# PSUM placement of the per-edge weight product in the `first_slots` phase

A Trainium2 kernel in raw Bass, reviewed for correctness before it was run.

## The reference

~~~python
import numpy as np
import jax
import jax.numpy as jnp
def _softmax(x, axis=-1):
    return jax.nn.softmax(x, axis=axis)
def _gelu(x):
    return jax.nn.gelu(x, approximate=True)
def _silu(x):
    return jax.nn.silu(x)
def _sigmoid(x):
    return jax.nn.sigmoid(x)
def _layernorm(x, axis=-1, eps=1e-05):
    m = jnp.mean(x, axis=axis, keepdims=True)
    v = jnp.var(x, axis=axis, keepdims=True)
    return (x - m) / jnp.sqrt(v + eps)
def _scatter_add(tgt, idx, src, axis=0):
    return tgt.at[idx].add(src)
def _segment_sum(src, seg, n):
    return jax.ops.segment_sum(src, seg, n)
kernel_name = 'mk_gnn_resnorm_d4_gnn_r64_f63da3'
def setup_inputs(seed: int=0):
    np.random.seed(seed)
    _w = jnp.asarray
    def _rec_inputs():
        import jax
        import jax.numpy as jnp
        _gk = jax.random.key(seed)
        x = -0.0003713 + 1 * jax.random.normal(jax.random.fold_in(_gk, 1), (50000, 128), jnp.float32)
        src = jax.random.randint(jax.random.fold_in(_gk, 2), (25000,), 0, 50000, jnp.int32)
        dst = jnp.minimum((50000 * jax.random.uniform(jax.random.fold_in(_gk, 3), (25000,)) ** 2.0).astype(jnp.int32), 49999)
        _o = jnp.argsort(dst, stable=True)
        src = src[_o]
        dst = dst[_o]
        edge_attr_64 = -5.16925e-05 + 1.00005 * jax.random.normal(jax.random.fold_in(_gk, 12), (25000, 64), jnp.float32)
        edge_weight = jax.random.uniform(jax.random.fold_in(_gk, 14), (25000,), jnp.float32, 0.0, 0.999999)
        return (x, src, dst, edge_attr_64, edge_weight)
    x, src, dst, edge_attr_64, edge_weight = _rec_inputs()
    def _L0_gnn_setup():
        import jax, jax.numpy as jnp
        import numpy as np
        N_NODES = 100000
        N_EDGES = 25000
        D_NODE = 128
        D_EDGE = 64
        HID = 128
        HEADS = 4
        N_LAYERS = 3
        LN_EPS = 1e-05
        NEG_SLOPE = 0.2
        def _layer_norm(x, g, b):
            mu = x.mean(-1, keepdims=True)
            var = ((x - mu) ** 2).mean(-1, keepdims=True)
            return (x - mu) * jax.lax.rsqrt(var + LN_EPS) * g + b
        def _gat(x, src, dst, ew, Wg, att_s, att_d, bias, n):
            h = (x @ Wg).reshape(n, HEADS, HID)
            a_s = jnp.einsum('nhc,hc->nh', h, att_s)
            a_d = jnp.einsum('nhc,hc->nh', h, att_d)
            logits = jax.nn.leaky_relu(a_s[src] + a_d[dst] + ew[:, None], NEG_SLOPE)
            m = jax.ops.segment_max(logits, dst, num_segments=n)
            ex = jnp.exp(logits - m[dst])
            denom = jax.ops.segment_sum(ex, dst, num_segments=n)
            alpha = ex / denom[dst]
            outs = []
            for hd in range(HEADS):
                msg = alpha[:, hd:hd + 1] * h[src, hd, :]
                outs.append(jax.ops.segment_sum(msg, dst, num_segments=n))
            return jnp.stack(outs, 1).mean(1) + bias
        key = jax.random.key(seed)
        ks = jax.random.split(key, 16)
        s = 0.05
        inp = {'node_features': jax.random.normal(ks[0], (N_NODES, D_NODE), jnp.float32), 'edge_index': jax.random.randint(ks[1], (2, N_EDGES), 0, N_NODES, jnp.int32), 'edge_attr': jax.random.normal(ks[2], (N_EDGES, D_EDGE), jnp.float32), 'W0': jax.random.normal(ks[3], (D_NODE, HID), jnp.float32) * s, 'b0': jnp.zeros((HID,), jnp.float32), 'We': jax.random.normal(ks[4], (N_LAYERS, D_EDGE, HID), jnp.float32) * s, 'be': jnp.zeros((N_LAYERS, HID), jnp.float32), 'Wg': jax.random.normal(ks[5], (N_LAYERS, HID, HEADS * HID), jnp.float32) * s, 'att_src': jax.random.normal(ks[6], (N_LAYERS, HEADS, HID), jnp.float32) * s, 'att_dst': jax.random.normal(ks[7], (N_LAYERS, HEADS, HID), jnp.float32) * s, 'bg': jnp.zeros((N_LAYERS, HID), jnp.float32), 'gamma': jnp.ones((N_LAYERS, HID), jnp.float32), 'beta': jnp.zeros((N_LAYERS, HID), jnp.float32)}
        return inp
    _L0_gnn_all = _L0_gnn_setup()
    _L0_gnn_in = {k: v for k, v in _L0_gnn_all.items() if k in ('W0', 'b0', 'We', 'be', 'Wg', 'att_src', 'att_dst', 'bg', 'gamma', 'beta')}
    del _L0_gnn_all
    def _L1_gnn_setup():
        import jax, jax.numpy as jnp
        import numpy as np
        N_NODES = 100000
        N_EDGES = 25000
        DIM = 128
        def _gcn_norm(edge_index, edge_weight, num_nodes, dtype):
            loop = jnp.arange(num_nodes, dtype=edge_index.dtype)
            row = jnp.concatenate([edge_index[0], loop])
            col = jnp.concatenate([edge_index[1], loop])
            w = jnp.concatenate([edge_weight, jnp.ones((num_nodes,), dtype=dtype)])
            deg = jax.ops.segment_sum(w, col, num_segments=num_nodes)
            dis = jnp.where(deg > 0, jax.lax.rsqrt(jnp.where(deg > 0, deg, 1.0)), 0.0)
            norm = dis[row] * w * dis[col]
            return (row, col, norm)
        key = jax.random.key(seed)
        ks = jax.random.split(key, 6)
        x = jax.random.normal(ks[0], (N_NODES, DIM), dtype=jnp.float32)
        edge_index = jax.random.randint(ks[1], (2, N_EDGES), 0, N_NODES, dtype=jnp.int64)
        edge_weight = jax.random.uniform(ks[2], (N_EDGES,), dtype=jnp.float32)
        s = 1.0 / np.sqrt(DIM)
        W1 = jax.random.normal(ks[3], (DIM, DIM), dtype=jnp.float32) * s
        b1 = jnp.zeros((DIM,), dtype=jnp.float32)
        W2 = jax.random.normal(ks[4], (DIM, DIM), dtype=jnp.float32) * s
        b2 = jnp.zeros((DIM,), dtype=jnp.float32)
        return {'x': x, 'edge_index': edge_index, 'edge_weight': edge_weight, 'W1': W1, 'b1': b1, 'W2': W2, 'b2': b2}
    _L1_gnn_all = _L1_gnn_setup()
    _L1_gnn_in = {k: v for k, v in _L1_gnn_all.items() if k in ('W1', 'b1', 'W2', 'b2')}
    del _L1_gnn_all
    def _L2_gnn_setup():
        import jax, jax.numpy as jnp
        import numpy as np
        N_NODES = 100000
        N_EDGES = 25000
        IN_CH = 128
        OUT_CH = 128
        def gcn_conv(x, edge_index, W, b):
            n = x.shape[0]
            loops = jnp.arange(n, dtype=edge_index.dtype)
            row = jnp.concatenate([edge_index[0], loops])
            col = jnp.concatenate([edge_index[1], loops])
            deg = jax.ops.segment_sum(jnp.ones_like(col, dtype=x.dtype), col, num_segments=n)
            dis = jnp.where(deg > 0, jax.lax.rsqrt(jnp.maximum(deg, 1e-12)), 0.0)
            norm = dis[row] * dis[col]
            xw = x @ W
            msgs = xw[row] * norm[:, None]
            out = jax.ops.segment_sum(msgs, col, num_segments=n)
            return out + b
        key = jax.random.key(seed)
        k1, k2, k3 = jax.random.split(key, 3)
        x = jax.random.normal(k1, (N_NODES, IN_CH), dtype=jnp.float32)
        edge_index = jax.random.randint(k2, (2, N_EDGES), 0, N_NODES, dtype=jnp.int64)
        W = jax.random.normal(k3, (IN_CH, OUT_CH), dtype=jnp.float32) * (1.0 / np.sqrt(IN_CH))
        b = jnp.zeros((OUT_CH,), dtype=jnp.float32)
        return {'x': x, 'edge_index': edge_index, 'W': W, 'b': b}
    _L2_gnn_all = _L2_gnn_setup()
    _L2_gnn_in = {k: v for k, v in _L2_gnn_all.items() if k in ('W', 'b')}
    del _L2_gnn_all
    def _L3_gnn_setup():
        import jax, jax.numpy as jnp
        import numpy as np
        N_NODES = 50000
        N_EDGES = 12500
        ENC_DIM = 128
        def _sage_layer(h, edge_src, edge_dst, W, b):
            n = h.shape[0]
            msg_sum = jax.ops.segment_sum(h[edge_src], edge_dst, num_segments=n)
            deg = jax.ops.segment_sum(jnp.ones_like(edge_dst, dtype=h.dtype), edge_dst, num_segments=n)
            m = msg_sum / jnp.maximum(deg, 1.0)[:, None]
            hc = jnp.concatenate([h, m], axis=1)
            return jax.nn.relu(hc @ W + b)
        key = jax.random.key(seed)
        k_h, k_s, k_d, k_w1, k_w2 = jax.random.split(key, 5)
        h = jax.random.normal(k_h, (N_NODES, ENC_DIM), dtype=jnp.float32)
        edge_src = jax.random.randint(k_s, (N_EDGES,), 0, N_NODES, dtype=jnp.int32)
        edge_dst = jax.random.randint(k_d, (N_EDGES,), 0, N_NODES, dtype=jnp.int32)
        scale = 1.0 / np.sqrt(2 * ENC_DIM)
        W1 = jax.random.normal(k_w1, (2 * ENC_DIM, ENC_DIM), dtype=jnp.float32) * scale
        b1 = jnp.zeros((ENC_DIM,), dtype=jnp.float32)
        W2 = jax.random.normal(k_w2, (2 * ENC_DIM, ENC_DIM), dtype=jnp.float32) * scale
        b2 = jnp.zeros((ENC_DIM,), dtype=jnp.float32)
        return {'h': h, 'edge_src': edge_src, 'edge_dst': edge_dst, 'W1': W1, 'b1': b1, 'W2': W2, 'b2': b2}
    _L3_gnn_all = _L3_gnn_setup()
    _L3_gnn_in = {k: v for k, v in _L3_gnn_all.items() if k in ('W1', 'b1', 'W2', 'b2')}
    del _L3_gnn_all
    return {'x': x, 'src': src, 'dst': dst, 'edge_attr_64': edge_attr_64, 'edge_weight': edge_weight, 'L0_gnn_W0': _L0_gnn_in['W0'], 'L0_gnn_b0': _L0_gnn_in['b0'], 'L0_gnn_We': _L0_gnn_in['We'], 'L0_gnn_be': _L0_gnn_in['be'], 'L0_gnn_Wg': _L0_gnn_in['Wg'], 'L0_gnn_att_src': _L0_gnn_in['att_src'], 'L0_gnn_att_dst': _L0_gnn_in['att_dst'], 'L0_gnn_bg': _L0_gnn_in['bg'], 'L0_gnn_gamma': _L0_gnn_in['gamma'], 'L0_gnn_beta': _L0_gnn_in['beta'], 'L1_gnn_W1': _L1_gnn_in['W1'], 'L1_gnn_b1': _L1_gnn_in['b1'], 'L1_gnn_W2': _L1_gnn_in['W2'], 'L1_gnn_b2': _L1_gnn_in['b2'], 'L2_gnn_W': _L2_gnn_in['W'], 'L2_gnn_b': _L2_gnn_in['b'], 'L3_gnn_W1': _L3_gnn_in['W1'], 'L3_gnn_b1': _L3_gnn_in['b1'], 'L3_gnn_W2': _L3_gnn_in['W2'], 'L3_gnn_b2': _L3_gnn_in['b2']}
def reference(x, src, dst, edge_attr_64, edge_weight, L0_gnn_W0, L0_gnn_b0, L0_gnn_We, L0_gnn_be, L0_gnn_Wg, L0_gnn_att_src, L0_gnn_att_dst, L0_gnn_bg, L0_gnn_gamma, L0_gnn_beta, L1_gnn_W1, L1_gnn_b1, L1_gnn_W2, L1_gnn_b2, L2_gnn_W, L2_gnn_b, L3_gnn_W1, L3_gnn_b1, L3_gnn_W2, L3_gnn_b2):
    import jax
    import jax.numpy as jnp
    def _L0_gnn_ref(node_features, edge_index, edge_attr, W0, b0, We, be, Wg, att_src, att_dst, bg, gamma, beta):
        import jax, jax.numpy as jnp
        import numpy as np
        N_NODES = 100000
        N_EDGES = 25000
        D_NODE = 128
        D_EDGE = 64
        HID = 128
        HEADS = 4
        N_LAYERS = 3
        LN_EPS = 1e-05
        NEG_SLOPE = 0.2
        def _layer_norm(x, g, b):
            mu = x.mean(-1, keepdims=True)
            var = ((x - mu) ** 2).mean(-1, keepdims=True)
            return (x - mu) * jax.lax.rsqrt(var + LN_EPS) * g + b
        def _gat(x, src, dst, ew, Wg, att_s, att_d, bias, n):
            h = (x @ Wg).reshape(n, HEADS, HID)
            a_s = jnp.einsum('nhc,hc->nh', h, att_s)
            a_d = jnp.einsum('nhc,hc->nh', h, att_d)
            logits = jax.nn.leaky_relu(a_s[src] + a_d[dst] + ew[:, None], NEG_SLOPE)
            m = jax.ops.segment_max(logits, dst, num_segments=n)
            ex = jnp.exp(logits - m[dst])
            denom = jax.ops.segment_sum(ex, dst, num_segments=n)
            alpha = ex / denom[dst]
            outs = []
            for hd in range(HEADS):
                msg = alpha[:, hd:hd + 1] * h[src, hd, :]
                outs.append(jax.ops.segment_sum(msg, dst, num_segments=n))
            return jnp.stack(outs, 1).mean(1) + bias
        n = node_features.shape[0]
        src, dst = (edge_index[0], edge_index[1])
        loop = jnp.arange(n, dtype=src.dtype)
        src_f = jnp.concatenate([src, loop])
        dst_f = jnp.concatenate([dst, loop])
        x = jax.nn.relu(node_features @ W0 + b0)
        for l in range(N_LAYERS):
            ew = (edge_attr @ We[l] + be[l]).mean(-1)
            ew_f = jnp.concatenate([ew, jnp.full((n,), ew.mean(), ew.dtype)])
            y = _gat(x, src_f, dst_f, ew_f, Wg[l], att_src[l], att_dst[l], bg[l], n)
            y = _layer_norm(y, gamma[l], beta[l])
            x = jax.nn.relu(x + y)
        return x
    def _L1_gnn_ref(x, edge_index, edge_weight, W1, b1, W2, b2):
        import jax, jax.numpy as jnp
        import numpy as np
        N_NODES = 100000
        N_EDGES = 25000
        DIM = 128
        def _gcn_norm(edge_index, edge_weight, num_nodes, dtype):
            loop = jnp.arange(num_nodes, dtype=edge_index.dtype)
            row = jnp.concatenate([edge_index[0], loop])
            col = jnp.concatenate([edge_index[1], loop])
            w = jnp.concatenate([edge_weight, jnp.ones((num_nodes,), dtype=dtype)])
            deg = jax.ops.segment_sum(w, col, num_segments=num_nodes)
            dis = jnp.where(deg > 0, jax.lax.rsqrt(jnp.where(deg > 0, deg, 1.0)), 0.0)
            norm = dis[row] * w * dis[col]
            return (row, col, norm)
        num_nodes = x.shape[0]
        row, col, norm = _gcn_norm(edge_index, edge_weight, num_nodes, x.dtype)
        def sgconv_relu(h, W, b):
            msg = h[row] * norm[:, None]
            agg = jax.ops.segment_sum(msg, col, num_segments=num_nodes)
            return jax.nn.relu(agg @ W.T + b)
        h = sgconv_relu(x, W1, b1)
        h = sgconv_relu(h, W2, b2)
        return h
    def _L2_gnn_ref(x, edge_index, W, b):
        import jax, jax.numpy as jnp
        import numpy as np
        N_NODES = 100000
        N_EDGES = 25000
        IN_CH = 128
        OUT_CH = 128
        def gcn_conv(x, edge_index, W, b):
            n = x.shape[0]
            loops = jnp.arange(n, dtype=edge_index.dtype)
            row = jnp.concatenate([edge_index[0], loops])
            col = jnp.concatenate([edge_index[1], loops])
            deg = jax.ops.segment_sum(jnp.ones_like(col, dtype=x.dtype), col, num_segments=n)
            dis = jnp.where(deg > 0, jax.lax.rsqrt(jnp.maximum(deg, 1e-12)), 0.0)
            norm = dis[row] * dis[col]
            xw = x @ W
            msgs = xw[row] * norm[:, None]
            out = jax.ops.segment_sum(msgs, col, num_segments=n)
            return out + b
        return jax.nn.relu(gcn_conv(x, edge_index, W, b))
    def _L3_gnn_ref(h, edge_src, edge_dst, W1, b1, W2, b2):
        import jax, jax.numpy as jnp
        import numpy as np
        N_NODES = 50000
        N_EDGES = 12500
        ENC_DIM = 128
        def _sage_layer(h, edge_src, edge_dst, W, b):
            n = h.shape[0]
            msg_sum = jax.ops.segment_sum(h[edge_src], edge_dst, num_segments=n)
            deg = jax.ops.segment_sum(jnp.ones_like(edge_dst, dtype=h.dtype), edge_dst, num_segments=n)
            m = msg_sum / jnp.maximum(deg, 1.0)[:, None]
            hc = jnp.concatenate([h, m], axis=1)
            return jax.nn.relu(hc @ W + b)
        h = _sage_layer(h, edge_src, edge_dst, W1, b1)
        h = _sage_layer(h, edge_src, edge_dst, W2, b2)
        return h
    edge_index = jnp.stack([src, dst])
    x = _layernorm(x + _L0_gnn_ref(x, edge_index, edge_attr_64, L0_gnn_W0, L0_gnn_b0, L0_gnn_We, L0_gnn_be, L0_gnn_Wg, L0_gnn_att_src, L0_gnn_att_dst, L0_gnn_bg, L0_gnn_gamma, L0_gnn_beta), axis=-1)
    x = _layernorm(x + _L1_gnn_ref(x, edge_index, edge_weight, L1_gnn_W1, L1_gnn_b1, L1_gnn_W2, L1_gnn_b2), axis=-1)
    x = _layernorm(x + _L2_gnn_ref(x, edge_index, L2_gnn_W, L2_gnn_b), axis=-1)
    x = _layernorm(x + _L3_gnn_ref(x, src, dst, L3_gnn_W1, L3_gnn_b1, L3_gnn_W2, L3_gnn_b2), axis=-1)
    return x
_drawn_inputs = setup_inputs
def setup_inputs(seed=0):
    import zlib
    import numpy as np
    out = dict(_drawn_inputs(seed))
    spreads = {'L0_gnn_b0': (0.0, 0.1),
     'L0_gnn_be': (0.0, 0.8),
     'L0_gnn_bg': (0.0, 0.1),
     'L0_gnn_gamma': (1.0, 0.2),
     'L0_gnn_beta': (0.0, 0.1),
     'L1_gnn_b1': (0.0, 0.1),
     'L1_gnn_b2': (0.0, 0.1),
     'L2_gnn_b': (0.0, 0.1),
     'L3_gnn_b1': (0.0, 0.1),
     'L3_gnn_b2': (0.0, 0.1)}
    factors = {'edge_attr_64': 8.0, 'L0_gnn_We': 8.0, 'L0_gnn_att_src': 6.964, 'L0_gnn_att_dst': 8.0}
    for name, (base, spread) in spreads.items():
        noise = np.random.default_rng([zlib.crc32(name.encode()), seed]).standard_normal(out[name].shape)
        drawn = base * np.exp(spread * noise) if base else spread * noise
        out[name] = jnp.asarray(drawn.astype(out[name].dtype))
    for name, factor in factors.items():
        out[name] = (out[name] * factor).astype(out[name].dtype)
    return out
~~~

## The kernel before

This version failed with a data race:

~~~text
PsumBankConflict: PSUM bank conflict (core 0): DVE READ(bank5) and the earlier PE WRITE(bank5) both use PSUM bank 5, partitions 0-31, and nothing orders them: the earlier instruction is PE instruction #2791 and engine DVE is only synchronized with PE instructions through #2783. Two engines may not access one 2048-byte PSUM bank within the same 32-partition quadrant at the same time, reads included and whether or not their bytes overlap (here partitions 0-127 on PE and 0-127 on DVE): the bank is one single-ported RAM per partition and the hardware does not arbitrate. On trn2 the NEFF runs to completion and NRT reports TRAINIUM_NC_ERROR_TYPE_PSUM_COLLISION (NRT_EXEC_COMPLETED_WITH_ERR, code 1004), a colliding read can return corrupted data and a colliding Activation or DVE write is mostly dropped; measured for every pairing of a PE write, an Activation read or write and a DVE read or write in one block, clean across quadrants and across banks. Order the two with a semaphore wait, or put them on different banks. (neuron-cc's scheduler fences such pairs, in a pass concourse does not run; Tile serializes the accesses to each PSUM bank.)
Prior Instruction I-6118 :  PE Matmult out=[dt.float32@bank5_set+73:[[512, 128], [1, 3]]] in=[dt.float32@w_edge_set:[[3, 64], [1, 3]], dt.float32@slot_ea1_set+384:[[512, 64], [1, 128]]] start_tensor_calc=True stop_tensor_calc=True tile_size=(64, 128) tile_position=(0, 0)  update:S[ew_made_4]++1
[cut]
~~~

Parts that the change does not touch are left out, as marked.

~~~python
from contextlib import ExitStack
import concourse.bass as bass
from concourse import mybir
F32 = mybir.dt.float32
I32 = mybir.dt.int32
ALU = mybir.AluOpType
ACT = mybir.ActivationFunctionType
AX = mybir.AxisListType
P = 128
D = 128
DE = 64
HEADS = 4
GB = 4
BIG = 1.0e6
FAR = 1.0e30
EPS = 1e-5
SLOPE = 0.2
ROW = 256
QUAD = P // GB
STEP = QUAD // HEADS
KEY, COEF, SELF, ALPHA = 2, 3, 6, 8
def sizes(n_nodes, n_edges):
# ... lines 23 to 63 left out
class Semaphores:
# ... lines 65 to 70 left out
    def __call__(self, name):
        self.held.append(self.nc.alloc_semaphore(name=f"{name}_{Semaphores.phases}"))
# ... lines 73 to 89 left out
def program(nc, io, n_nodes, n_edges):
# ... lines 91 to 95 left out
    with ctx:
        def sb(name, shape, dt=F32):
            return ctx.enter_context(nc.sbuf_tensor(name, shape, dt))
        whole = [nc.dram_tensor(f"table{n}", (n_rows, D), F32, kind="Internal").ap() for n in range(8)]
        tables = [Table(v[0:n_slots, :], v[n_slots:, :], v) for v in whole]
        final = Table(None, io["out"])
        state_t = [nc.dram_tensor(f"state_t{n}", (nb * P, GB * P), F32, kind="Internal").ap() for n in range(3)]
        delta_t = nc.dram_tensor("delta_t", (nb * P, GB * P), F32, kind="Internal").ap()
        picks = nc.dram_tensor("picks", (nb * P, GB * P), F32, kind="Internal").ap()
        picks_t = nc.dram_tensor("picks_t", (nb * P, GB * P), F32, kind="Internal").ap()
        tail_list = nc.dram_tensor("tail_list", (1, n_tiles), I32, kind="Internal").ap()
        edge_score = nc.dram_tensor("edge_score", (nb, GB * HEADS, P), F32, kind="Internal").ap()
        self_score = nc.dram_tensor("self_score", (nb, GB * HEADS, P), F32, kind="Internal").ap()
        row_map = nc.dram_tensor("row_map", (n_rows_nodes, 4), F32, kind="Internal").ap()
# ... lines 110 to 117 left out
        meta = sb("meta", [P, n_tiles, 12])
        w_edge = sb("w_edge", [DE, 3])
        be1 = sb("be1", [P, 3])
        ones = sb("ones", [P, P])
# ... lines 122 to 154 left out
        bank = [ctx.enter_context(nc.psum_tensor(f"bank{k}", [P, 512], F32)) for k in range(8)]
# ... lines 156 to 235 left out
        def edge_structure():
            with ExitStack() as c, Semaphores(nc) as sem:
                def s(name, shape, dt=F32):
                    return c.enter_context(nc.sbuf_tensor(name, shape, dt))
# ... lines 240 to 259 left out
                with nc.Block() as block:
# ... lines 261 to 324 left out
                    def _(dve):
# ... lines 326 to 406 left out
                        st(nc.vector.tensor_copy(parts(dst_row[:, :]), bank[7][:, 0:2 * rq].rearrange("p (j q) -> p j q", j=2)))
                        st(nc.vector.tensor_reduce(w_edge[:, :], wet[:, :, :], AX.X, ALU.add))
                        st(nc.vector.tensor_scalar(w_edge[:, :], w_edge[:, :], 1.0 / D, None, ALU.mult))
                        st(nc.vector.tensor_reduce(be1[:, :], bem[:, :, :], AX.X, ALU.add))
                        st(nc.vector.tensor_scalar(be1[:, :], be1[:, :], 1.0 / D, None, ALU.mult))
        def coefficients():
            with ExitStack() as c, Semaphores(nc) as sem:
                ew_sum = c.enter_context(nc.sbuf_tensor("ew_sum", [P, 4], F32))
# ... lines 415 to 458 left out
        def layer_weights(w_first, b_first, beta_col, bias):
            with ExitStack() as c, Semaphores(nc) as sem:
                def s(name, shape, dt=F32):
                    return c.enter_context(nc.sbuf_tensor(name, shape, dt))
# ... lines 463 to 541 left out
        def node_chain(w_first, b_first, beta_col, bias):
            n_batches = 2 * nb
            with ExitStack() as c, Semaphores(nc) as sem:
                def s(name, shape, dt=F32):
                    return c.enter_context(nc.sbuf_tensor(name, shape, dt))
# ... lines 547 to 567 left out
                placed, fetched = (ctx.enter_context(nc.semaphore(f"map_{what}")) for what in ("placed", "fetched"))
# ... lines 569 to 828 left out
                        def last_invert(b):
                            r = b.half
                            dve.wait_ge(z_dev, b.count(1, 1))
                            nc.vector.reciprocal(dev[3][r][:, :], dev[3][r][:, :]).then_inc(z_inverse, 1)
                        def last_shift(b):
                            r = b.half
                            dve.wait_ge(z_inverse, b.count(1, 1))
                            nc.vector.scalar_tensor_tensor(shift[r][:, :], stat[r][:, :, 0], -1.0, dev[3][r][:, :],
                                                           ALU.mult, ALU.mult).then_inc(z_scaled, 1)
                        def step(at):
                            b = at(9)
                            if b:
                                add_last(b)
                            b = at(4)
                            if b:
                                scale(0, b, rows[1][b.slot])
                            b = at(10)
                            if b:
                                last_invert(b)
                            b = at(9)
                            if b:
                                residual(b)
                            b = at(6)
                            if b:
                                invert(1, b)
                            b = at(10)
                            if b:
                                last_shift(b)
                            b = at(7)
                            if b:
                                relu_rows(1, b)
                            b = at(6)
                            if b:
                                scale(1, b, rows[2][b.slot])
                            b = at(8)
                            if b:
                                invert(2, b)
                            b = at(9)
                            if b:
                                moments(b)
                            b = at(2)
                            if b:
                                first_hidden(b)
                            b = at(8)
                            if b:
                                scale(2, b, z[b.half])
                            b = at(9)
                            if b:
                                aggregate(b)
                            b = at(4)
                            if b:
                                relu_rows(0, b)
                            b = at(3)
                            if b:
                                invert(0, b)
                        skewed(dve, n_batches, 10, step, 4)
        def first_slots(w_first, b_first, beta_col):
            with ExitStack() as c, Semaphores(nc) as sem:
                def pairs(name, shape=(P, GB * P)):
                    return [c.enter_context(nc.sbuf_tensor(f"{name}{r}", list(shape), F32)) for r in range(2)]
                def fours(name):
                    return [c.enter_context(nc.sbuf_tensor(f"{name}{r}", [P, GB * P], F32)) for r in range(4)]
                xt, hidden = pairs("slot_xt"), pairs("slot_hidden")
                ht, rows, pick, pick_t = (fours(n) for n in ("slot_ht", "slot_rows", "slot_pick", "slot_pick_t"))
                x = [c.enter_context(nc.sbuf_tensor(f"slot_x{r}", [P, GB, D], F32)) for r in range(4)]
                gathered = [ctx.enter_context(nc.semaphore(f"gathered_raw{r}")) for r in range(4)]
                scores, now_key = pairs("slot_scores", (P, P)), pairs("now_key", (P, GB))
                ea = [c.enter_context(nc.sbuf_tensor(f"slot_ea{r}", [DE, GB * P], F32)) for r in range(4)]
                x_turned, xt_made, h_made, hidden_made, ht_made, h_turned, rows_made = (sem(x) for x in (
                    "x_turned", "xt_made", "h_made", "hidden_made", "ht_made", "h_turned", "rows_made"))
                picks_turned, pick_t_made, tails_in, tails_out = (sem(x) for x in ("picks_turned", "pick_t_made", "tails_in", "tails_out"))
                sc_made, sc_out, key_read, pick_made, ew_made, ew_read, sp_pace = (sem(x) for x in (
                    "sc_made", "sc_out", "key_read", "pick_made", "ew_made", "ew_read", "sp_pace"))
                ea_in = [sem(f"ea_in{r}") for r in range(4)]
                stored, ht_stored, pick_stored, pick_t_stored = ([sem(f"{x}{r}") for r in range(4)] for x in (
                    "stored", "ht_stored", "pick_stored", "pick_t_stored"))
                sc_stored = [sem(f"sc_stored{r}") for r in range(2)]
                n_head = early_from[2] // GB
                with nc.Block() as block:
                    @block.sync
                    def _(sp):
                        sp.dma_start(tail_list, dst_row[P - 1:P, :]).then_inc(tails_in, 16)
                        sp.wait_ge(tails_in, 16)
                        for k in range(n_tails):
                            n = min(P, n_tiles - k * P)
                            sp.dma_start(tail_index[0:n, k:k + 1],
                                         tail_list[:, k * P:k * P + n].rearrange("a t -> t a")).then_inc(tails_out, 16)
                        def step(at):
                            b = at(0)
                            if b:
                                r = b.slot
                                hold(sp, ew_made, b.count(1, -3))
                                sp.sem_inc(sp_pace, 1)
                                v = io["ea_turned"].rearrange("(b f) e -> b f e", f=DE)[bass.ds(b.batch(), 1), :, :]
                                sp.dma_start(ea[r][:, :], v.rearrange("a f e -> (a f) e")).then_inc(ea_in[r], 16)
                            b = at(2)
                            if b:
                                r = b.slot
                                sp.wait_ge(pick_made, b.count(1, 1))
                                sp.sem_inc(sp_pace, 1)
                                sp.dma_start(turned_batch(picks, b), pick[r][:, :]).then_inc(pick_stored[r], 16)
                            b = at(3)
                            if b:
                                r = b.slot
                                sp.wait_ge(ht_made, b.count(1, 1))
                                sp.sem_inc(sp_pace, 1)
                                sp.dma_start(turned_batch(state_t[0], b), ht[r][:, :]).then_inc(ht_stored[r], 16)
                                sp.wait_ge(pick_t_made, b.count(1, 1))
                                sp.sem_inc(sp_pace, 1)
                                sp.dma_start(turned_batch(picks_t, b), pick_t[r][:, :]).then_inc(pick_t_stored[r], 16)
                            b = at(4)
                            if b:
                                r = b.slot
                                sp.wait_ge(rows_made, b.count(1, 1))
                                sp.sem_inc(sp_pace, 1)
                                sp.dma_start(batch_rows(tables[0].slots, b.batch()), rows[r][:, :]).then_inc(stored[r], 16)
                                sp.wait_ge(sc_out, b.count(1, 1))
                                sp.sem_inc(sp_pace, 1)
                                sp.dma_start(one_batch(self_score, b), scores[b.half][0:P:STEP, :]).then_inc(sc_stored[b.half], 16)
                        skewed(sp, nb, 4, step, 4)
                        for r in range(4):
                            for done in (stored, ht_stored, pick_stored, pick_t_stored):
                                sp.wait_ge(done[r], 16 * ((nb + 3 - r) // 4))
                        for r in range(2):
                            sp.wait_ge(sc_stored[r], 16 * ((nb + 1 - r) // 2))
                        sp.wait_ge(tails_out, 16 * n_tails)
                    @block.gpsimd
                    def _(pool):
                        for b in range(n_head, nb):
                            r = b % 4
                            if b > n_head + 3:
                                pool.wait_ge(x_turned, b - 3)
                            for g in range(GB):
                                t = b * GB + g
                                nc.gpsimd.indirect_dma_start(
                                    out=x[r][:, g, :], out_offset=None, in_=io["x"],
                                    in_offset=bass.IndirectOffsetOnAxis(ap=dst_node[:, t:t + 1], axis=0)).then_inc(gathered[r], 16)
                    @block.tensor
                    def _(pe):
                        pe.wait_ge(gathered_early, 16 * early_from[2])
                        def raw_rows(b):
                            if b.batch() < n_head:
                                return early_x[:, b.batch() * GB:(b.batch() + 1) * GB, :]
                            pe.wait_ge(gathered[b.slot], 64 * ((b.batch() - n_head) // 4 + 1))
                            return x[b.slot]
                        def edge_product(b):
                            pe.wait_ge(ea_in[b.slot], b.ring4(16))
                            hold(pe, ew_read, b.count(1, -1))
                            for g in range(GB):
                                at_g = b.half * 64 + 3 * g
                                ins = nc.tensor.matmul(bank[5][:, at_g:at_g + 3], ea[b.slot][:, g * P:(g + 1) * P], w_edge[:, :],
                                                       start=True, stop=True)
                            ins.then_inc(ew_made, 1)
                        def step(at):
                            b = at(0)
                            if b:
                                hold(pe, xt_made, b.count(1, 0))
                                rows_x = raw_rows(b)
                                for g in range(GB):
                                    ins = nc.tensor.transpose(bank[0][:, g * P:(g + 1) * P], rows_x[:, g, :], ident[:, :])
                                ins.then_inc(x_turned, 1)
                                edge_product(b)
                            b = at(1)
                            if b:
                                pe.wait_ge(xt_made, b.count(1, 1))
                                hold(pe, hidden_made, b.count(1, 0))
                                nc.tensor.matmul(bank[1][:, :], w_first[:, :], xt[b.half][:, :], start=True,
                                                 stop=True).then_inc(h_made, 1)
                                pe.wait_ge(pick_made, b.count(1, 1))
                                hold(pe, pick_t_made, b.count(1, 0))
                                for g in range(GB):
                                    ins = nc.tensor.transpose(bank[4][:, g * P:(g + 1) * P], pick[b.slot][:, g * P:(g + 1) * P], ident[:, :])
                                ins.then_inc(picks_turned, 1)
                            b = at(2)
                            if b:
                                pe.wait_ge(ht_made, b.count(1, 1))
                                hold(pe, rows_made, b.count(1, 0))
                                for g in range(GB):
                                    ins = nc.tensor.transpose(bank[2][:, g * P:(g + 1) * P], ht[b.slot][:, g * P:(g + 1) * P], ident[:, :])
                                ins.then_inc(h_turned, 1)
                                hold(pe, sc_out, b.count(1, 0))
                                for g in range(GB):
                                    ins = nc.tensor.matmul(bank[3][g * QUAD:(g + 1) * QUAD, 0:P], w_sum[:, 0, :],
                                                           ht[b.slot][:, g * P:(g + 1) * P], start=True, stop=True,
                                                           tile_position=(0, g * QUAD))
                                ins.then_inc(sc_made, 1)
                        skewed(pe, nb, 2, step, 64)
                    @block.scalar
                    def _(act):
                        def step(at):
                            b = at(0)
                            if b:
                                act.wait_ge(x_turned, b.count(1, 1))
                                hold(act, h_made, b.count(1, -1))
                                nc.scalar.copy(xt[b.half][:, :], bank[0][:, :]).then_inc(xt_made, 1)
                            b = at(1)
                            if b:
                                r = b.half
                                act.wait_ge(h_made, b.count(1, 1))
                                nc.scalar.activation(hidden[r][:, :], bank[1][:, :], ACT.Relu,
                                                     bias=b_first[:, 0:1]).then_inc(hidden_made, 1)
                                act.wait_ge(hidden_made, b.count(1, 1))
                                hold(act, sc_made, b.count(1, -1))
                                hold(act, ht_stored[b.slot], b.ring4(16, -16))
                                nc.scalar.activation(ht[b.slot][:, :], hidden[r][:, :], ACT.Identity,
                                                     bias=beta_col[:, 0:1]).then_inc(ht_made, 1)
                                act.wait_ge(picks_turned, b.count(1, 1))
                                hold(act, pick_t_stored[b.slot], b.ring4(16, -16))
                                nc.scalar.copy(pick_t[b.slot][:, :], bank[4][:, :]).then_inc(pick_t_made, 1)
                            b = at(2)
                            if b:
                                act.wait_ge(sc_made, b.count(1, 1))
                                hold(act, sc_stored[b.half], b.ring(16, -16))
                                nc.scalar.copy(scores[b.half][:, :], bank[3][:, 0:P]).then_inc(sc_out, 1)
                        skewed(act, nb, 2, step, 4)
                    @block.vector
                    def _(dve):
                        def step(at):
                            b = at(0)
                            if b:
                                r = b.half
                                t = bass.ds(b.batch() * GB, GB)
                                nc.vector.tensor_copy(now_key[r][:, :], meta[:, t, KEY]).then_inc(key_read, 1)
                                dve.wait_ge(key_read, b.count(1, 1))
                                hold(dve, pick_stored[b.slot], b.ring4(16, -16))
                                hold(dve, picks_turned, b.count(1, -1))
                                for k in range(GB):
                                    ins = nc.vector.tensor_scalar(pick[b.slot][:, k * P:(k + 1) * P], iota[:, :], now_key[r][:, k:k + 1],
                                                                  None, ALU.is_equal)
                                ins.then_inc(pick_made, 1)
                            b = at(2)
                            if b:
                                dve.wait_ge(h_turned, b.count(1, 1))
                                hold(dve, stored[b.slot], b.ring4(16, -16))
                                nc.vector.tensor_copy(rows[b.slot][:, :], bank[2][:, :]).then_inc(rows_made, 1)
                            b = at(0)
                            if b:
                                dve.wait_ge(ew_made, b.count(1, 1))
                                made = bank[5][:, b.half * 64:b.half * 64 + 3 * GB].rearrange("p (g k) -> p k g", k=3)
                                nc.vector.tensor_copy(ew[:, :, bass.ds(b.batch() * GB, GB)], made).then_inc(ew_read, 1)
                        skewed(dve, nb, 2, step, 4)
        def edge_scores(l, first, second, t_in, t_mid, t_out, start, end, solo=False):
            n_part, patch = end - start, l and not start
            with ExitStack() as c, Semaphores(nc) as sem:
                def s(name, shape, dt=F32):
                    return c.enter_context(nc.sbuf_tensor(f"{name}_s{l + 3 * solo}", shape, dt))
                def pairs(name, shape=(P, GB, D)):
                    return [s(f"{name}{r}", list(shape)) for r in range(2)]
                def fours(name):
                    return [s(f"{name}{r}", [P, GB, D]) for r in range(4)]
                src_got, own_rows, pick_t, dt = (fours(n) for n in ("src_got", "own_rows", "pick_t", "dt"))
                delta = pairs("delta")
                scores = pairs("scores", (P, P))
                halves = range(1 if solo else 2)
                x, z = ([fours(f"{n}{h}_") for h in halves] for n in ("x", "z"))
                xt = pairs("xt")
                w1, w2, b2 = s("w1", [P, D]), s("w2", [P, D]), s("b2", [P, GB * D])
                if first:
                    ht, mid, b1 = pairs("ht"), [fours(f"mid{h}_") for h in halves], s("b1", [P, 1])
                stat6, stat = s("stat6", [P, GB, 6]), pairs("stat", (P, GB, 2))
                dev, shift = pairs("dev", (P, GB)), pairs("shift", (P, GB))
                tails = [s(f"tails{k}", [P, D]) for k in range(n_tails)] if patch else []
                gathered = [ctx.enter_context(nc.semaphore(f"gathered{l + 3 * solo}_{r}")) for r in range(4)]
                tails_in = ctx.enter_context(nc.semaphore(f"tails_in{l + 3 * solo}"))
                spread_made, delta_made, d_turned, dt_made, sig_made, sig_out = (sem(x) for x in (
                    "spread_made", "delta_made", "d_turned", "dt_made", "sig_made", "sig_out"))
                turned, xt_made, h_made, ht_made, h_turned, mid_made, y_made, z_read, z_moments, z_stat, z_dev, z_inverse, z_scaled, z_made = (
                    sem(x) for x in ("turned", "xt_made", "h_made", "ht_made", "h_turned", "mid_made", "y_made", "z_read",
                                     "z_moments", "z_stat", "z_dev", "z_inverse", "z_scaled", "z_made"))
                bias_set = [sem(f"bias_set{h}") for h in range(2)]
                dt_stored, own_in, pick_in = ([sem(f"{n}{r}") for r in range(4)] for n in ("dt_stored", "own_in", "pick_in"))
                sc_stored = [sem(f"sc_stored{r}") for r in range(2)]
                x_in, mid_stored, z_stored = ([[sem(f"{n}{h}{r}") for r in range(4)] for h in range(2)] for n in (
                    "x_in", "mid_stored", "z_stored"))
                w_in, tails_out, banks_open, sp_pace, dve_pace = (sem(x) for x in ("w_in", "tails_out", "banks_open", "sp_pace", "dve_pace"))
                n_w = 4 if first else 2
                b_t = bank[0:2]
                b_y = [bank[4], bank[6]] if first else bank[2:4]
                b_spread, b_delta, b_score = (bank[5], bank[5], bank[7]) if first else bank[4:7]
                set_by_dve = (0, 1) if first else (0,)
                def flat(t):
                    return t[:, :, :].rearrange("p g d -> p (g d)")
                def nth(b, h):
                    return b if solo else b.twin(h)
                def side(b, h):
                    return b.half if solo else h
                with nc.Block() as block:
                    @block.sync
                    def _(sp):
                        sp.dma_start(w2[:, :], second[0]).then_inc(w_in, 16)
                        sp.dma_start(b2[:, :], second[1]).then_inc(w_in, 16)
                        if first:
                            sp.dma_start(w1[:, :], first[0]).then_inc(w_in, 16)
                            sp.dma_start(b1[:, :], first[1]).then_inc(w_in, 16)
                        def load_rows(b, h):
                            n = nth(b, h)
                            hold(sp, z_read, n.count(1, -3 if solo else -7))
                            sp.sem_inc(sp_pace, 1)
                            sp.dma_start(flat(x[h][b.slot]), batch_rows(t_in.nodes, 2 * start + b.twin(h).batch())).then_inc(x_in[h][b.slot], 16)
                        def load_own(b):
                            hold(sp, spread_made, b.count(1, -3))
                            sp.sem_inc(sp_pace, 1)
                            sp.dma_start(flat(own_rows[b.slot]), batch_rows(tables[l].slots, start + b.batch())).then_inc(own_in[b.slot], 16)
                        def load_picks(b):
                            hold(sp, spread_made, b.count(1, -3))
                            sp.sem_inc(sp_pace, 1)
                            sp.dma_start(flat(pick_t[b.slot]), turned_batch(picks_t, b, start)).then_inc(pick_in[b.slot], 16)
                        def store_middle(b, h):
                            n = nth(b, h)
                            sp.wait_ge(mid_made, n.count(1, 1))
                            sp.sem_inc(sp_pace, 1)
                            sp.dma_start(batch_rows(t_mid.nodes, 2 * start + b.twin(h).batch()), flat(mid[h][b.slot])).then_inc(mid_stored[h][b.slot], 16)
                        def store_rows(b, h):
                            n = nth(b, h)
                            sp.wait_ge(z_made, n.count(1, 1))
                            sp.sem_inc(sp_pace, 1)
                            sp.dma_start(batch_rows(t_out.nodes, 2 * start + b.twin(h).batch()), flat(z[h][b.slot])).then_inc(z_stored[h][b.slot], 16)
                        def store_delta(b):
                            sp.wait_ge(dt_made, b.count(1, 1))
                            sp.sem_inc(sp_pace, 1)
                            sp.dma_start(turned_batch(delta_t, b, start), flat(dt[b.slot])).then_inc(dt_stored[b.slot], 16)
                        def store_score(b):
                            sp.wait_ge(sig_out, b.count(1, 1))
                            sp.sem_inc(sp_pace, 1)
                            sp.dma_start(one_batch(edge_score, b, start), scores[b.half][0:P:STEP, :]).then_inc(sc_stored[b.half], 16)
                        def early(b):
                            return isinstance(b.i, int) and b.batch() < 2
                        for c in range(2):
                            for h in halves:
                                load_rows(Batch(0, c, 4), h)
                        if patch:
                            sp.wait_ge(tails_in, 16 * n_tails)
                            tail_rows = tables[l].slots.rearrange("(b p g) d -> b p g d", p=P, g=GB)[:, P - 1, :, :]
                            for k in range(n_tails):
                                lo, hi = k * P // GB, min((k + 1) * P // GB, nb)
                                sp.dma_start(tail_rows[lo:hi, :, :], tails[k][0:(hi - lo) * GB, :]).then_inc(tails_out, 16)
                            sp.wait_ge(tails_out, 16 * n_tails)
                        def loads(b):
                            load_own(b)
                            load_picks(b)
                            if not early(b):
                                for h in halves:
                                    load_rows(b, h)
                        def step_two(at):
                            b = at(0)
                            if b:
                                loads(b)
                            b = at(4)
                            if b:
                                store_middle(b, 0)
                                store_middle(b, 1)
                                store_delta(b)
                                store_score(b)
                            b = at(5)
                            if b:
                                store_rows(b, 0)
                                store_rows(b, 1)
                        def step_one(at):
                            b = at(0)
                            if b:
                                loads(b)
                            b = at(4)
                            if b:
                                store_rows(b, 0)
                                store_rows(b, 1)
                            b = at(5)
                            if b:
                                store_delta(b)
                                store_score(b)
                        def step_solo(at):
                            b = at(0)
                            if b:
                                loads(b)
                            b = at(5)
                            if b:
                                store_middle(b, 0)
                                store_delta(b)
                                store_score(b)
                            b = at(6)
                            if b:
                                store_rows(b, 0)
                        skewed(sp, n_part, 6 if solo else 5, step_solo if solo else step_two if first else step_one, 4)
                        for r in range(4):
                            for h in halves:
                                if first:
                                    sp.wait_ge(mid_stored[h][r], 16 * ((n_part + 3 - r) // 4))
                                sp.wait_ge(z_stored[h][r], 16 * ((n_part + 3 - r) // 4))
                            sp.wait_ge(dt_stored[r], 16 * ((n_part + 3 - r) // 4))
# ... lines 1217 to 1600 left out
        def softmax(layer):
            with ExitStack() as c, Semaphores(nc) as sem:
                lr, sr = (c.enter_context(nc.sbuf_tensor(f"{n}_{layer}", [rq, HEADS, ROW], F32)) for n in ("edge_r", "self_r"))
                inverse = c.enter_context(nc.sbuf_tensor(f"inverse_{layer}", [P, 2, 4 * rq], F32))
                shift = c.enter_context(nc.sbuf_tensor(f"self_shift_{layer}", [P, HEADS], F32))
# ... lines 1606 to 1704 left out
        def attend(l):
            last = l == 2
            with ExitStack() as c, Semaphores(nc) as sem:
                def s(name, shape, dt=F32):
                    return c.enter_context(nc.sbuf_tensor(f"{name}_m{l}", shape, dt))
# ... lines 1710 to 2143 left out
        def convolve(n, mode, norm, t_in, t_out, t_res, weights, bias_io, nodes=None):
            sage, placing = mode == "sage", t_out is final
            m = 2 if sage else int(mode[3])
            with ExitStack() as c, Semaphores(nc) as sem:
                def s(name, shape, dt=F32):
                    return c.enter_context(nc.sbuf_tensor(f"{name}_c{n}", shape, dt))
# ... lines 2150 to 2157 left out
                gathered = [ctx.enter_context(nc.semaphore(f"gathered_c{n}_{r}")) for r in range(4)]
                placed = [ctx.enter_context(nc.semaphore(f"placed_c{n}_{r}")) for r in range(4)]
# ... lines 2160 to 2640 left out
        early_x = raw_early.enter_context(nc.sbuf_tensor("early_x", [P, early_from[2], D], F32))
        gathered_early, dst_in = (ctx.enter_context(nc.semaphore(x)) for x in ("gathered_early", "dst_in"))
        edge_structure()
        first = ExitStack()
        with first:
            w_first = first.enter_context(nc.sbuf_tensor("w_first", [P, D], F32))
            b_first = first.enter_context(nc.sbuf_tensor("b_first", [P, 2], F32))
            beta_col = first.enter_context(nc.sbuf_tensor("beta_col", [P, 3], F32))
            with ExitStack() as rows_first:
                bias = rows_first.enter_context(nc.sbuf_tensor("bias", [P, 3, GB, D], F32))
# ... lines 2651 to 2672 left out
def kernel(**inputs):
# ... lines 2674 to 2716 left out
    for k in ("L1_gnn_b1", "L1_gnn_b2", "L2_gnn_b", "L3_gnn_b1", "L3_gnn_b2"):
        io["b_" + k] = wide(_np.tile(a[k], GB))
# ... lines 2719 to 2722 left out
    aps = {k: nc.dram_tensor(f"in_{k}_dram", v.shape, _mybir.dt.from_np(v.dtype), kind="ExternalInput").ap()
           for k, v in io.items()}
    aps["out"] = nc.dram_tensor("out_0_dram", (n_rows_nodes, D), _mybir.dt.float32, kind="ExternalOutput").ap()
# ... lines 2726 to 2729 left out
~~~

## The change

`first_slots` computes the three per-layer edge weights of each batch of four edge tiles on the tensor engine. The vector engine then copies them into the resident `ew` array. The product is double-buffered so that the tensor engine can form batch b+1 while batch b is being copied out. The two halves now occupy the first 12 columns of two separate PSUM banks, 5 and 6, chosen by `b.half`, in place of two column ranges of one bank.

~~~diff
--- before.py
+++ after.py
@@ -974,10 +974,10 @@
                         def edge_product(b):
                             pe.wait_ge(ea_in[b.slot], b.ring4(16))
                             hold(pe, ew_read, b.count(1, -1))
                             for g in range(GB):
-                                at_g = b.half * 64 + 3 * g
-                                ins = nc.tensor.matmul(bank[5][:, at_g:at_g + 3], ea[b.slot][:, g * P:(g + 1) * P], w_edge[:, :],
+                                at_g = 3 * g
+                                ins = nc.tensor.matmul(bank[5 + b.half][:, at_g:at_g + 3], ea[b.slot][:, g * P:(g + 1) * P], w_edge[:, :],
                                                        start=True, stop=True)
                             ins.then_inc(ew_made, 1)
                         def step(at):
                             b = at(0)
@@ -1063,9 +1063,9 @@
                                 nc.vector.tensor_copy(rows[b.slot][:, :], bank[2][:, :]).then_inc(rows_made, 1)
                             b = at(0)
                             if b:
                                 dve.wait_ge(ew_made, b.count(1, 1))
-                                made = bank[5][:, b.half * 64:b.half * 64 + 3 * GB].rearrange("p (g k) -> p k g", k=3)
+                                made = bank[5 + b.half][:, 0:3 * GB].rearrange("p (g k) -> p k g", k=3)
                                 nc.vector.tensor_copy(ew[:, :, bass.ds(b.batch() * GB, GB)], made).then_inc(ew_read, 1)
                         skewed(dve, nb, 2, step, 4)
         def edge_scores(l, first, second, t_in, t_mid, t_out, start, end, solo=False):
             n_part, patch = end - start, l and not start
~~~

## The check

The check is the build for the chip, then a run in the instruction-level simulator with its race detector on. The run must end, and the outputs must be finite and agree with the reference within bounds. The ways it can end:

A. it passes
B. a data race: two accesses to the same memory (SBUF, PSUM or DRAM) that nothing orders, a PSUM bank conflict among them
C. a semaphore race: a wait that different increments can meet, or an increment or clear that is not ordered with a wait and can change what the wait sees
D. deadlock or hang: instructions wait on each other for ever, whether the build finds the cycle, the simulator stops, or the run times out
E. NaN or inf turns up in an output or on the way
F. wrong values: finite, but they differ from the reference by more than the check allows
G. a read of memory that was never written or still holds another tile's data, or an access out of bounds
H. the build refuses the kernel: no space, an operand or instruction that the hardware rules do not allow, or a check of the builder such as low-precision accumulation
I. the chip stops the program with an error

## The review, before the run

**Banks 5 and 6, the changed place.** The tensor engine writes `bank[5 + b.half][:, at_g:at_g + 3]` and the vector engine reads `bank[5 + b.half][:, 0:3 * GB]`.

- The reported conflict was batch 1's fourth matmul (offset 73 = 64 + 9) against batch 0's read. Those two now use banks 6 and 5. The Trainium skill's PSUM page (Partial Sum Buffer) makes bank × quadrant the unit of collision, so a different bank is enough.
- Reuse of one bank: `hold(pe, ew_read, b.count(1, -1))` waits for b−1 reads, so batches 0..b−2 are out. Batch b−2 is the last user of that bank. Batch 2 waits for one read and batch 3 for two.
- Read after write: `dve.wait_ge(ew_made, b.count(1, 1))` waits for b+1. The increment sits on the last of four in-order matmuls.

**Other users of bank 6.** The whole of `first_slots` is shown and uses banks 0 to 5 otherwise: 0 and 1 and 4 and 3 are read by ACT, 2 by DVE. Bank 6 was free. Earlier and later phases are separate blocks.

**Other banks of the phase.** Each is single-buffered and guarded by the count of the previous read: `xt_made`, `hidden_made`, `pick_t_made`, `rows_made` and `sc_out`, all with `b.count(1, 0)`. These are safe.

**Shapes and bits.** Four writes at 0, 3, 6 and 9 of width 3 fill exactly the 12 columns read, so nothing unwritten is read. Every matmul is a complete group with `start=True`, so clearing the bank's bits loses no sum. The rearrange `p (g k) -> p k g` gives [128, 3, 4], which matches the slice of `ew`. `b.half` already indexes Python lists (`xt[b.half]`), so it is a plain integer and `5 + b.half` is 5 or 6.

**`ea` slots.** SP reloads a slot after `hold(sp, ew_made, b.count(1, -3))`, so batch b−4 has been multiplied. PE waits on a semaphore per slot with `b.ring4(16)`. The next DMA on that slot follows that wait, so no two loads mix their increments.

**Progress.**
- PE trip i needs `ew_read` ≥ i−1 (DVE trip i−2), `pick_made` ≥ i (DVE trip i−1) and `rows_made` ≥ i−2 (DVE trip i−1).
- DVE trip i needs `picks_turned` ≥ i−1 (PE trip i−1), then `h_turned` ≥ i−1 and `ew_made` ≥ i+1 (PE trip i).
- SP trip i starts with `ew_made` ≥ i−3 (PE trip i−4). Its stores lag by two to four trips and the rings are four deep, except that of `scores`, which is two deep and which ACT writes only at lag two.
- ACT trip i needs only PE trip i and older stores. No cycle appears.

**End of the phase.** Nobody waits for the last `ew_read`. In DVE order, however, the last `ew` copy precedes the last two `rows_made` copies, and SP waits for those before `stored`. The final reads of banks 5 and 6 and the final writes of `ew` are therefore ordered before SP leaves.

**Remaining buffers.**
- `pick` is held by `pick_stored` and `picks_turned`.
- `xt` is held by `h_made`, and `ht` by `sc_made` and `ht_stored`.
- `scores` is held by `sc_stored`.
- `x` on Pool is held by `x_turned` at b−3, with 64 increments per batch.
- `now_key` is rewritten two batches later by the engine that reads it, with an own-engine `key_read` wait between.

**Numerics.** The product is fp32 with K = 64. Moving the output changes no value.

**Least trust.** The earlier run stopped at the second trip's writes, so it says nothing about later trips or phases. Two things are out of sight. One is that `coefficients`, which declares `ew_sum`, runs after `first_slots` has filled `ew`. The other is the bank sharing in `edge_scores`, where `b_spread` and `b_delta` are both `bank[5]`. The suffix 4 in `ew_made_4` would fit structure, layer weights, node chain and then this phase, with `coefficients` later.

A 0.77, B 0.08, C 0.03, D 0.03, E 0.02, F 0.03, G 0.02, H 0.01, I 0.01

Forecast: A

## The result

The version passed the check. It also gave the right result on a Trainium2 chip.

## Why

The fault that was removed is pinned by the earlier run. The reported write is `bank5_set+73` fed from `slot_ea1_set+384`. Column 73 is 64 + 3·3, so the old code had `b.half` = 1 and g = 3, with `b.slot` = 1.

The message also says DVE was synchronized with PE through #2783, while the write is #2791, eight later. In PE trip 0 only `at(0)` runs, ending with batch 0's fourth edge matmul. Trip 1 opens with four transposes and four edge matmuls. If the numbering counts just those, #2783 is batch 0's last edge matmul and #2791 is batch 1's. A later pair does not fit: from trip 2 on, DVE first waits for `h_turned`, and the next batch's last edge matmul is then the twelfth PE matmul or transpose after that point.

So batch 0's read met batch 1's write. Nothing ordered them, because `hold(pe, ew_read, b.count(1, -1))` asks batch 1 for zero reads. The two column ranges did not overlap, but they shared bank 5. The Trainium skill's PSUM page says that two engines collide on one bank and quadrant whatever the columns.

After the change the halves are `bank[5 + b.half][:, at_g:at_g + 3]`. Batch 1 writes bank 6 while batch 0 is read from bank 5. The unchanged hold is now exactly deep enough. Batch b waits for b−1 reads, which covers batches 0 to b−2, and b−2 is the last user of the same bank. Batch 2 waits for one read and batch 3 for two.

In the other direction, `dve.wait_ge(ew_made, b.count(1, 1))` waits for b+1 increments. Each is attached to the last of four matmuls.

Small slips that would have broken it (none was run):
- Loosening the hold to −2 would let batch 2 write bank 5 while batch 0's read is pending, which is the same conflict again.
- Choosing bank 4 as the second bank would put the product beside the pick transposes, which ACT reads with `nc.scalar.copy(pick_t[b.slot][:, :], bank[4][:, :])`.
- Changing only the writer would leave DVE reading column 64 of bank 5 for odd batches, where this phase no longer writes.

Keeping one bank and tightening the hold to `b.count(1, 0)` would also order the pair, at the cost of the overlap. That was not run.

The values are unchanged. Columns 0, 3, 6 and 9, three wide, fill the 12 columns of `0:3 * GB`. The rearrange gives `p k g`, as the slice of `ew` needs. Each matmul has `start=True, stop=True`, so no partial sum depends on the bank's bits.

No cycle arises. PE trip i needs `ew_read` from DVE trip i−2 and `pick_made` from DVE trip i−1. DVE trip i needs `ew_made` from PE trip i.

The evidence does not settle what closes the phase. The last `ew` copy is followed on DVE by the last two `rows_made` copies, which SP's stores wait for. Whether that order or the end of the block is what the next phase relies on cannot be told from the pass alone. The pass covers the left-out phases as a whole without saying which lines protect them.

## On a chip

A simulator pass leaves open the chip's real timing: the skill's PSUM page says that the hardware does not arbitrate a bank collision, so an ordering that the race detector failed to model could appear there as an error status or wrong data. Here the chip run also gave the right result, which closes the question for the run that was made.

## The review in hindsight

The forecast of A was right. The deciding step was to count the unchanged hold against the new layout: "`hold(pe, ew_read, b.count(1, -1))` waits for b−1 reads, so batches 0..b−2 are out. Batch b−2 is the last user of that bank." Together with the `ew_made` wait, and with listing the banks used in `first_slots` and finding bank 6 free, that closes the changed place.

One step was stated more firmly than it was shown: "The reported conflict was batch 1's fourth matmul (offset 73 = 64 + 9) against batch 0's read." Offset 73 gives half 1 and g = 3 but not the batch, and batches 1, 5 and 9 share slot 1. The instruction numbers #2783 and #2791, eight apart, were printed and would have supported the batch.

The end-of-phase step reasons from DVE program order and SP's wait for the last `rows_made` copies. It does not say whether the order of issue also gives the order of completion. The pass does not contradict it.

## What to carry to other kernels

Double-buffering in PSUM needs two banks, or two quadrants, when one engine writes while another reads; separate columns of one bank still collide. After moving a buffer, count the reuse wait again: with two banks the writer of batch b must wait for the read of batch b−2. Check too that no other code in the same phase uses the newly chosen bank, and that writer and reader changed their bank and their columns together.
